# A change to a kernel

A Trainium2 kernel in Tile for eight cores. Each change is traced through the code before it is run; then its result is given, and at the end why.

## The inputs

From the reference program:

~~~python
kernel_name = 'mk_adj_resnorm_d2_adj_256_7b468e'
~~~

The reference program's inputs, by name, type and shape, before any split over the cores:

~~~text
x: bfloat16 [16, 1024, 256]
adj: bfloat16 [1024, 1024]
L0_gnn_para: bfloat16 [1, 256, 32, 32]
L0_gnn_kv_w: bfloat16 [256, 512]
L1_gnn_W1: bfloat16 [512, 256]
L1_gnn_b1: bfloat16 [512]
L1_gnn_g1: bfloat16 [512]
L1_gnn_be1: bfloat16 [512]
L1_gnn_W2: bfloat16 [256, 512]
L1_gnn_b2: bfloat16 [256]
L1_gnn_g2: bfloat16 [256]
L1_gnn_be2: bfloat16 [256]
~~~

## The kernel

This version passes the check below.

~~~python
import numpy as np
import concourse.bass as bass
from concourse import mybir
from concourse.libnrt import (
    PhysicalAddress,
    get_dma_mask_from_physical,
    logical_to_physical_core_id,
)
from concourse.masks import make_identity
BF = mybir.dt.bfloat16
F32 = mybir.dt.float32
ACT = mybir.ActivationFunctionType
OP = mybir.AluOpType
AX = mybir.AxisListType
ENG = mybir.EngineType
P = 128
NB = 2
N = 1024
NT = 8
C = 256
H = 512
HEADS = 4
HD = 64
EPS = 1e-5
ROWS = 16 * 1024
GROUPS = [list(range(8))]
PIECES = [1, 1] + [2] * 7
def input_shard_spec():
    return {"x": (("core_a", "core_b", "hbm"), None, None)}
class Filler:
    def __init__(self):
        self.gens = []
    def add(self, *gens):
        self.gens.extend(gens)
    def take(self, n):
        while n > 0 and self.gens:
            try:
                next(self.gens[0])
                n -= 1
            except StopIteration:
                self.gens.pop(0)
    def drain(self):
        self.take(10 ** 9)
def kernel(tc, ins, outs):
    nc = tc.nc
    x, adj = ins["x"], ins["adj"]
    para, kv_w = ins["L0_gnn_para"], ins["L0_gnn_kv_w"]
    W1, g1, be1 = ins["L1_gnn_W1"], ins["L1_gnn_g1"], ins["L1_gnn_be1"]
    W2, g2, be2 = ins["L1_gnn_W2"], ins["L1_gnn_g2"], ins["L1_gnn_be2"]
    out = outs[0]
    scale = float((1.0 + 1e-06) / (np.sqrt(HD) + 1e-06))
    with tc.sbuf_pool(name="const", bufs=1) as cp, \
         tc.sbuf_pool(name="work", bufs=2) as wp, \
         tc.sbuf_pool(name="pp", bufs=2) as pp, \
         tc.psum_pool(name="ps_s", bufs=2) as pss, \
         tc.psum_pool(name="ps_o", bufs=2) as pso, \
         tc.psum_pool(name="ps_g", bufs=2) as psg, \
         tc.manual_schedule(engines={ENG.PE, ENG.Activation, ENG.DVE, ENG.Pool}):
        xs = [cp.tile([P, NT, C], BF, name=f"xs{b}") for b in range(NB)]
        xT = [cp.tile([P, 2, N], BF, name=f"xT{b}") for b in range(NB)]
        kvw = cp.tile([P, 2, 512], BF, name="kvw")
        adjs = cp.tile([P, NT, N], BF, name="adjs")
        adjT = cp.tile([P, NT, N], BF, name="adjT")
        par = cp.tile([P, 2, N], BF, name="par")
        w1T = cp.tile([P, 2, H], BF, name="w1T")
        w2T = cp.tile([P, 4, C], BF, name="w2T")
        w2n = cp.tile([P, 2, H], BF, name="w2n")
        gb1 = cp.tile([P, 2, 4], BF, name="gb1")
        gb2 = cp.tile([P, 2, 2], BF, name="gb2")
        def load_xT(b, ct, eng):
            eng.dma_start_transpose(out=xT[b][:, ct, :], in_=x[b, :, ct * P:(ct + 1) * P])
        def load_x(b, eng):
            eng.dma_start(out=xs[b][:], in_=x[b].rearrange("(t p) c -> p t c", p=P))
        load_xT(0, 0, nc.sync)
        load_xT(0, 1, nc.sync)
        nc.scalar.dma_start(out=kvw[:], in_=kv_w.rearrange("(t p) c -> p t c", p=P))
        for i in range(4):
            nc.sync.dma_start(out=adjs[:, 2 * i:2 * i + 2, :], in_=adj[256 * i:256 * i + 256, :].rearrange("(t p) c -> p t c", p=P))
            if i == 0:
                load_x(0, nc.sync)
        nc.sync.dma_start(out=par[:], in_=para[0].rearrange("(t p) a b -> p t (a b)", p=P))
        load_xT(1, 0, nc.sync)
        load_xT(1, 1, nc.sync)
        load_x(1, nc.sync)
        for mt in range(NT):
            nc.sync.dma_start_transpose(out=adjT[:, mt, :], in_=adj[:, mt * P:(mt + 1) * P])
        for kt in range(2):
            nc.sync.dma_start_transpose(out=w1T[:, kt, :], in_=W1[:, kt * P:(kt + 1) * P])
        for ot in range(4):
            nc.sync.dma_start_transpose(out=w2T[:, ot, :], in_=W2[:, ot * P:(ot + 1) * P])
        nc.sync.dma_start(out=w2n[:], in_=W2.rearrange("(t p) c -> p t c", p=P))
        nc.sync.dma_start(out=gb1[:, 0, :], in_=g1.rearrange("(t p) -> p t", p=P))
        nc.sync.dma_start(out=gb1[:, 1, :], in_=be1.rearrange("(t p) -> p t", p=P))
        nc.sync.dma_start(out=gb2[:, 0, :], in_=g2.rearrange("(t p) -> p t", p=P))
        nc.sync.dma_start(out=gb2[:, 1, :], in_=be2.rearrange("(t p) -> p t", p=P))
        cmean = cp.tile([P, P], BF, name="cmean")
        nc.vector.memset(cmean[:], 1.0 / C)
        onesw = cp.tile([P, 512], BF, name="ones")
        ones = onesw[:, 0:P]
        nc.vector.memset(onesw[:], 1.0)
        mhalf = cp.tile([P, 8], F32, name="mhalf")
        nc.vector.memset(mhalf[:], -0.5)
        epst = cp.tile([P, 1], F32, name="epst")
        nc.vector.memset(epst[:], EPS)
        ident = cp.tile([P, P], BF, name="ident")
        make_identity(nc, ident[:])
        mones = cp.tile([P, 1], BF, name="mones")
        nc.vector.memset(mones[:], -1.0)
        kT = [cp.tile([P, 2, N], BF, name=f"kT{b}") for b in range(NB)]
        qT = [cp.tile([P, 2, N], BF, name=f"qT{b}") for b in range(NB)]
        v = [cp.tile([P, NT, HEADS, HD + 1], BF, name=f"v{b}") for b in range(NB)]
        wg = [cp.tile([P, NT, N], BF, name=f"wg{b}") for b in range(NB)]
        x1 = [cp.tile([P, NT, C], BF, name=f"x1{b}") for b in range(NB)]
        x1s = [xT[b][:].rearrange("p a (t c) -> p (a t) c", c=C) for b in range(NB)]
        agT = [cp.tile([P, 2, N], BF, name=f"agT{b}") for b in range(NB)]
        hT = [wg[0][:, 4 * b:4 * b + 4, :] for b in range(NB)]
        dinvb = cp.tile([P, N], F32, name="dinvb")
        dinv = cp.tile([P, NT], F32, name="dinv")
        dall = cp.tile([P, 16, 4], F32, name="dall")
        hstats = cp.tile([P, 4, 4, 6], F32, name="hstats")
        for b in range(NB):
            nc.gpsimd.memset(v[b][:, :, :, HD:HD + 1], 1.0)
        def gen():
            return psg.tile([P, 512], F32, name="gen", tag="gen")
        def keep_warm(n, cols):
            t = gen()
            for i in range(n):
                nc.tensor.matmul(t[:, 0:cols], lhsT=ones[:], rhs=onesw[:, 0:cols], start=True, stop=True)
        def bank_o():
            return pso.tile([P, 512], F32, name="o", tag="o")
        def banks_s():
            return pss.tile([P, 2, 512], F32, name="s", tag="s")
        later = []
        def defer(steps, fn):
            later.append([steps, fn])
            later.sort(key=lambda e: e[0])
        def tick():
            for e in later:
                e[0] -= 1
            while later and later[0][0] <= 0:
                later.pop(0)[1]()
        def cmean_rows(b, t):
            for q in range(2):
                for ct in range(2):
                    nc.tensor.matmul(t[q], lhsT=cmean[:], rhs=xT[b][:, ct, q * 512:(q + 1) * 512], start=(ct == 0), stop=(ct == 1))
        def cmean_cols(b):
            cnp = gen()
            for nt in range(NT):
                for ct in range(2):
                    nc.tensor.matmul(cnp[:, nt:nt + 1], lhsT=xT[b][:, ct, nt * P:(nt + 1) * P], rhs=cmean[:, 0:1], start=(ct == 0), stop=(ct == 1))
            return cnp
        def cmean_cols_out(cnp):
            cn = wp.tile([P, NT], F32, name="cn")
            nc.vector.tensor_scalar(out=cn[:], in0=cnp[:, 0:NT], scalar1=-0.5, scalar2=None, op0=OP.mult)
            return cn
        def wg_tanh(b, nt, cm, cn):
            th = wp.tile([P, N], BF, name="th", bufs=6)
            nc.scalar.activation(th[:], cm, ACT.Tanh, bias=cn[:, nt:nt + 1], scale=0.5)
            return th
        def wg_rest(b, nt, th, eng):
            ti = th[:].bitcast(mybir.dt.uint16)
            nc.vector.tensor_scalar(out=ti, in0=ti, scalar1=0x7FFF, scalar2=None, op0=OP.bitwise_and)
            nc.vector.tensor_scalar(out=th[:], in0=th[:], scalar1=-1.0, scalar2=1.0, op0=OP.mult, op1=OP.add)
            eng.tensor_tensor(out=wg[b][:, nt, :], in0=th[:], in1=adjs[:, nt, :], op=OP.mult)
        def k_group(b, ct, q):
            t = gen()
            for k in range(2):
                nc.tensor.matmul(t[:], lhsT=kvw[:, k, ct * P:(ct + 1) * P], rhs=xT[b][:, k, q * 512:(q + 1) * 512], start=(k == 0), stop=(k == 1))
            return t, kT[b][:, ct, q * 512:(q + 1) * 512]
        def k_proj(b, cts):
            for ct in cts:
                for q in range(2):
                    t, dst = k_group(b, ct, q)
                    yield
                    nc.vector.tensor_copy(dst, t[:])
                    yield
        def v_group(b, n2):
            t = gen()
            for j in range(2):
                nt = 2 * n2 + j
                for k in range(2):
                    nc.tensor.matmul(t[:, j * 256:(j + 1) * 256], lhsT=xT[b][:, k, nt * P:(nt + 1) * P], rhs=kvw[:, k, 256:512], start=(k == 0), stop=(k == 1))
            return v[b][:, 2 * n2:2 * n2 + 2, :, 0:HD], t[:].rearrange("p (j h d) -> p j h d", j=2, h=HEADS)
        def v_proj(b):
            for n2 in range(NT // 2):
                dst, t = v_group(b, n2)
                yield
                nc.vector.tensor_copy(dst, t)
                yield
        cs = cp.tile([P, 2, NT], F32, name="cs")
        def col_sums(i, src):
            t = gen()
            for mt in range(NT):
                for k in range(NT):
                    nc.tensor.matmul(t[:, mt:mt + 1], lhsT=src[:, k, mt * P:(mt + 1) * P], rhs=ones[:, 0:1], start=(k == 0), stop=(i == 0 and k == NT - 1))
                if i:
                    nc.tensor.matmul(t[:, mt:mt + 1], lhsT=diags[:, mt, :], rhs=mones[:], start=False, stop=True)
                if mt % 2:
                    yield
            nc.vector.tensor_copy(cs[:, i, :], t[:, 0:NT])
        diags = cp.tile([P, NT, P], BF, name="diags")
        def diagonals():
            for t in range(NT):
                nc.gpsimd.tensor_tensor(out=diags[:, t, :], in0=adjs[:, t, t * P:(t + 1) * P], in1=ident[:], op=OP.mult)
        def add_identity():
            for mt in range(NT):
                dg = adjT[:, mt, mt * P:(mt + 1) * P]
                nc.gpsimd.tensor_tensor(out=dg, in0=dg, in1=ident[:], op=OP.add)
        def deg_pow():
            ds2 = wp.tile([P, NT], F32, name="dsum2")
            nc.vector.scalar_tensor_tensor(out=ds2[:], in0=cs[:, 0, :], scalar=1.0, in1=cs[:, 1, :], op0=OP.add, op1=OP.add)
            nc.gpsimd.tensor_tensor(out=dinv[:], in0=ds2[:], in1=mhalf[:, 0:NT], op=OP.pow)
            defer(4, deg_dia)
        dias = [[cp.tile([P, P], BF, name=f"dg{t}{i}") for i in range(2)] for t in range(NT)]
        def deg_dia():
            hi = wp.tile([P, NT], BF, name="dhi")
            nc.vector.tensor_copy(hi[:], dinv[:])
            lo = wp.tile([P, NT], F32, name="dlo")
            nc.vector.tensor_tensor(out=lo[:], in0=dinv[:], in1=hi[:], op=OP.subtract)
            hi32 = wp.tile([P, NT], F32, name="dhi32")
            nc.vector.tensor_copy(hi32[:], hi[:])
            for t in range(NT):
                for i, src in enumerate((hi32, lo)):
                    nc.gpsimd.tensor_scalar(out=dias[t][i][:], in0=ident[:], scalar1=src[:, t:t + 1], scalar2=None, op0=OP.mult)
        def deg_rows():
            for half in range(2):
                bc = gen()
                for j in range(4):
                    for i in range(2):
                        nc.tensor.matmul(bc[:, j * P:(j + 1) * P], lhsT=ones[:], rhs=dias[half * 4 + j][i][:], start=(i == 0), stop=(i == 1))
                    if j % 2:
                        yield
                nc.vector.tensor_copy(dinvb[:, half * 512:(half + 1) * 512], bc[:])
        def once(fn):
            fn()
            return
            yield
        def q_out(b, ct, q, t):
            sl = qT[b][:, ct, q * 512:(q + 1) * 512]
            gp = wp.tile([P, 512], BF, name="gp")
            nc.vector.tensor_tensor(out=gp[:], in0=t, in1=par[:, ct, q * 512:(q + 1) * 512], op=OP.mult)
            nc.vector.tensor_scalar(out=sl, in0=gp[:], scalar1=0.0, scalar2=None, op0=OP.max)
        def g_fill(b, qs):
            for q in qs:
                for ct in range(2):
                    t = gen()
                    for k in range(NT):
                        nc.tensor.matmul(t[:], lhsT=xs[b][:, k, ct * P:(ct + 1) * P], rhs=wg[b][:, k, q * 512:(q + 1) * 512], start=(k == 0), stop=(k == NT - 1))
                        yield
                    q_out(b, ct, q, t[:])
        def pv_pieces(b, q, ct, p, tail=False):
            for hh in range(2):
                h = 2 * ct + hh
                o = bank_o()[:, 0:4 * (HD + 1)].rearrange("p (t d) -> p t d", t=4)
                for qt in range(4):
                    for kt in range(NT):
                        nc.tensor.matmul(o[:, qt, :], lhsT=p[:, kt, hh, qt * P:(qt + 1) * P], rhs=v[b][:, kt, h, :], start=(kt == 0), stop=(kt == NT - 1))
                    if qt < 3:
                        yield
                d = dall[:, (b * 2 + q) * 4 + h, :].unsqueeze(2)
                rc = wp.tile([P, 4, 1], F32, name="rc")
                nc.vector.tensor_copy(d, o[:, :, HD:HD + 1])
                nc.vector.reciprocal(rc[:], d)
                nc.vector.tensor_tensor(out=x1[b][:, q * 4:(q + 1) * 4, h * HD:(h + 1) * HD], in0=o[:, :, 0:HD], in1=rc[:].to_broadcast([P, 4, HD]), op=OP.mult)
                if ct == 1 and hh == 1:
                    ln1(b, q, tail)
                yield
        def ln1(b, q, tail):
            ts = slice(4 * q, 4 * q + 4)
            a = x1[b]
            nc.vector.tensor_tensor(out=a[:, ts, :], in0=a[:, ts, :], in1=xs[b][:, ts, :], op=OP.add)
            st = wp.tile([P, 4, 6], F32, name="st")
            mv = wp.tile([P, 4, 2], F32, name="mv")
            for t in range(4):
                nc.vector.bn_stats(st[:, t, :], a[:, 4 * q + t, :])
            for t in range(4):
                nc.vector.bn_aggr(mv[:, t, :], st[:, t, :])
            ve = wp.tile([P, 4], F32, name="ve")
            nc.vector.tensor_scalar(out=ve[:], in0=mv[:, :, 1], scalar1=EPS, scalar2=None, op0=OP.add)
            r = wp.tile([P, 4], F32, name="rl")
            nc.gpsimd.tensor_tensor(out=r[:], in0=ve[:], in1=mhalf[:, 0:4], op=OP.pow)
            if tail:
                tail_apply(b, q, mv, r)
            else:
                defer(3, lambda: apply_ln1(b, q, mv, r))
        def apply_ln1(b, q, mv, r):
            a = x1[b]
            if (b, q) == (0, 0):
                for t in range(4):
                    tt = 4 * q + t
                    nc.gpsimd.tensor_scalar(out=a[:, tt, :], in0=a[:, tt, :], scalar1=mv[:, t, 0:1], scalar2=r[:, t:t + 1], op0=OP.subtract, op1=OP.mult)
                return
            r2 = wp.tile([P, 4], F32, name="r2")
            nc.vector.tensor_tensor(out=r2[:], in0=r[:], in1=dinv[:, 4 * q:4 * q + 4], op=OP.mult)
            for t in range(4):
                tt = 4 * q + t
                nc.vector.tensor_scalar(out=x1s[b][:, tt, :], in0=a[:, tt, :], scalar1=mv[:, t, 0:1], scalar2=r2[:, t:t + 1], op0=OP.subtract, op1=OP.mult)
            for t in range(4):
                tt = 4 * q + t
                nc.gpsimd.tensor_scalar(out=a[:, tt, :], in0=a[:, tt, :], scalar1=mv[:, t, 0:1], scalar2=r[:, t:t + 1], op0=OP.subtract, op1=OP.mult)
        def scale_x1(b, q):
            for tt in range(4 * q, 4 * q + 4):
                nc.vector.tensor_scalar(out=x1s[b][:, tt, :], in0=x1[b][:, tt, :], scalar1=dinv[:, tt:tt + 1], scalar2=None, op0=OP.mult)
        def tail_apply(b, q, mv, r):
            apply_ln1(b, q, mv, r)
        def agg_out(b, dt, q, t):
            sl = slice(q * 512, (q + 1) * 512)
            nc.vector.tensor_tensor(out=agT[b][:, dt, sl], in0=t, in1=dinvb[:, sl], op=OP.mult)
        def agg_mm(b, dt, q, k, t):
            nc.tensor.matmul(t, lhsT=x1s[b][:, k, dt * P:(dt + 1) * P], rhs=adjT[:, k, q * 512:(q + 1) * 512], start=(k == 0), stop=(k == NT - 1))
        def agg(b, q):
            ts = [gen(), gen()]
            for half in range(2):
                for dt in range(2):
                    for k in range(4 * half, 4 * half + 4):
                        agg_mm(b, dt, q, k, ts[dt][:])
                        yield
                    if half:
                        agg_out(b, dt, q, ts[dt][:])
        def lin1(b, q, banks):
            sl = slice(q * 512, (q + 1) * 512)
            for ot in range(4):
                t = banks[ot % len(banks)]()
                for k in range(2):
                    nc.tensor.matmul(t[:], lhsT=w1T[:, k, ot * P:(ot + 1) * P], rhs=agT[b][:, k, sl], start=(k == 0), stop=(k == 1))
                    yield
                if b == 1 or ot % 2:
                    nc.scalar.copy(hT[b][:, ot, sl], t[:])
                else:
                    nc.vector.tensor_copy(hT[b][:, ot, sl], t[:])
                nc.vector.bn_stats(hstats[:, ot, b * 2 + q, :], t[:])
        keep_warm(32, P)
        fill = Filler()
        cm0 = banks_s()
        cmean_rows(0, [cm0[:, 0, :], cm0[:, 1, :]])
        cn0 = cmean_cols_out(cmean_cols(0))
        gq0, gq1 = banks_s(), [bank_o(), bank_o()]
        gt = {(0, 0): gq0[:, 0, :], (1, 0): gq0[:, 1, :], (0, 1): gq1[0][:], (1, 1): gq1[1][:]}
        pool_nt = (1, 3, 5)
        order = [0, 2, 1, 4, 3, 6, 5, 7]
        kgs = [(0, 0), (0, 1)]
        cm0f = cm0[:].rearrange("p a f -> p (a f)")
        done = 0
        for nt in range(NT):
            kg = k_group(0, *kgs[nt]) if nt < 2 else None
            wg_rest(0, nt, wg_tanh(0, nt, cm0f, cn0), nc.gpsimd if nt in pool_nt else nc.vector)
            if kg:
                nc.scalar.copy(kg[1], kg[0][:])
            if nt == 7:
                cn1p = cmean_cols(1)
                cmt = [gen(), gen()]
                cmean_rows(1, [t[:] for t in cmt])
                cn1 = wp.tile([P, NT], F32, name="cn")
                nc.scalar.activation(cn1[:], cn1p[:, 0:NT], ACT.Copy, scale=-0.5)
                cm1 = wp.tile([P, N], F32, name="cm1", bufs=1)
                for q in range(2):
                    nc.scalar.copy(cm1[:, q * 512:(q + 1) * 512], cmt[q][:])
            if nt >= 2:
                for k in order[:NT if nt == NT - 1 else nt - 1][done:]:
                    for q in range(2):
                        for ct in range(2):
                            nc.tensor.matmul(gt[ct, q], lhsT=xs[0][:, k, ct * P:(ct + 1) * P], rhs=wg[0][:, k, q * 512:(q + 1) * 512], start=(done == 0), stop=(done == NT - 1))
                    done += 1
                if nt < 5:
                    keep_warm(2, 512)
            if nt == 1:
                keep_warm(5, 512)
        for n2 in range(4):
            vg = v_group(0, n2)
            nc.scalar.copy(*vg)
        diagonals()
        for q in range(2):
            for ct in range(2):
                q_out(0, ct, q, gt[ct, q])
        fill.add(k_proj(0, [1]), col_sums(0, adjs), k_proj(1, [0, 1]), v_proj(1), col_sums(1, adjT), g_fill(1, [0]), once(add_identity), once(deg_pow), g_fill(1, [1]), deg_rows())
        units = [(b, q, ct) for b in range(NB) for q in range(2) for ct in range(2)]
        prev = None
        tanh_at = {2 * i: i for i in range(NT)}
        for u, (b, q, ct) in enumerate(units):
            p = pp.tile([P, NT, 2, 512], BF, name="p")
            for kt in range(NT):
                s = banks_s()
                for hh in range(2):
                    nc.tensor.matmul(s[:, hh, :], lhsT=kT[b][hh * HD:(hh + 1) * HD, ct, kt * P:(kt + 1) * P],
                                     rhs=qT[b][hh * HD:(hh + 1) * HD, ct, q * 512:(q + 1) * 512], start=True, stop=True)
                nc.scalar.activation(p[:, kt, :, :], s[:], ACT.Exp, scale=scale)
                step = u * NT + kt
                if step in tanh_at:
                    nt = tanh_at[step]
                    th = wg_tanh(1, nt, cm1[:], cn1)
                    defer(3, lambda nt=nt, th=th: wg_rest(1, nt, th, nc.gpsimd))
                if step == 34:
                    fill.drain()
                    scale_x1(0, 0)
                if step == 38:
                    fill.add(agg(0, 0), lin1(0, 0, [gen]), agg(0, 1), lin1(0, 1, [gen]))
                tick()
                if prev is not None:
                    next(prev)
                fill.take(2)
            prev = pv_pieces(b, q, ct, p, tail=(u == 7))
        fill.drain()
        for _ in prev:
            pass
        aq = [banks_s(), banks_s()]
        for q in range(2):
            for dt in range(2):
                for k in range(4):
                    agg_mm(1, dt, q, k, aq[q][:, dt, :])
        for q in range(2):
            for dt in range(2):
                for k in range(4, NT):
                    agg_mm(1, dt, q, k, aq[q][:, dt, :])
            for dt in range(2):
                agg_out(1, dt, q, aq[q][:, dt, :])
        fill.add(lin1(1, 0, [gen, bank_o]), lin1(1, 1, [gen, bank_o]))
        fill.drain()
        keep_warm(18, 512)
        mv1 = cp.tile([P, 4, 2], F32, name="mv1")
        for ot in range(4):
            nc.vector.bn_aggr(mv1[:, ot, :], hstats[:, ot, :, :])
        def moments_out(name, mv, w):
            snd = cp.tile([P, 2 * w], F32, name="snd" + name)
            msq = cp.tile([P, w], F32, name="msq" + name)
            nc.vector.scalar_tensor_tensor(out=msq[:], in0=mv[:, :, 0], scalar=0.125, in1=mv[:, :, 0], op0=OP.mult, op1=OP.mult)
            nc.vector.tensor_scalar(out=snd[:, 0:w], in0=mv[:, :, 0], scalar1=0.125, scalar2=None, op0=OP.mult)
            nc.vector.scalar_tensor_tensor(out=snd[:, w:2 * w], in0=mv[:, :, 1], scalar=0.125, in1=msq[:], op0=OP.mult, op1=OP.add)
            return snd
        snd1 = moments_out("1", mv1, 4)
        rcv1 = cp.tile([P, 8, 8], F32, name="rcv1")
        with tc.collective(replica_groups=GROUPS, shared_outs=[rcv1[:]], sems=1) as cc:
            (recv,) = cc.sems
            inc = cc.remote_dma_broadcast_einops(rcv1[:], snd1[:], remote_sem=recv, repeat="R p f -> S p R f")
            cc.wait_inc(recv, inc, acquire=[rcv1[:]])
        def moments(name, rcv, w, gamma, beta, neg):
            mom = cp.tile([P, 2 * w], F32, name="mom" + name)
            nc.vector.tensor_reduce(out=mom[:], in_=rcv[:].rearrange("p r f -> p f r"), axis=AX.X, op=OP.add)
            m2 = cp.tile([P, w], F32, name="m2" + name)
            nc.vector.tensor_tensor(out=m2[:], in0=mom[:, 0:w], in1=mom[:, 0:w], op=OP.mult)
            var = cp.tile([P, w], F32, name="var" + name)
            nc.vector.tensor_tensor(out=var[:], in0=mom[:, w:2 * w], in1=m2[:], op=OP.subtract)
            sd = cp.tile([P, w], F32, name="sd" + name)
            nc.scalar.activation(sd[:], var[:], ACT.Sqrt, bias=epst[:])
            rs_ = cp.tile([P, w], F32, name="rs" + name)
            nc.vector.reciprocal(rs_[:], sd[:])
            sc = cp.tile([P, w], F32, name="sc" + name)
            nc.vector.tensor_tensor(out=sc[:], in0=rs_[:], in1=gamma, op=OP.mult)
            ms = cp.tile([P, w], F32, name="ms" + name)
            nc.vector.tensor_tensor(out=ms[:], in0=mom[:, 0:w], in1=sc[:], op=OP.mult)
            sh = cp.tile([P, w], F32, name="sh" + name)
            a, b_ = (ms[:], beta) if neg else (beta, ms[:])
            nc.vector.tensor_tensor(out=sh[:], in0=a, in1=b_, op=OP.subtract)
            return sc, sh
        sc1, nb1 = moments("1", rcv1, 4, gb1[:, 0, :], gb1[:, 1, :], True)
        t1 = cp.tile([P, 4], F32, name="t1")
        nc.vector.tensor_scalar(out=t1[:], in0=nb1[:], scalar1=-1.0, scalar2=None, op0=OP.mult)
        def relu1(b, q):
            sl = slice(q * 512, (q + 1) * 512)
            for ot in (0, 2, 1, 3):
                a = hT[b][:, ot, sl]
                if ot < 2:
                    nc.vector.tensor_scalar(out=a, in0=a, scalar1=sc1[:, ot:ot + 1], scalar2=nb1[:, ot:ot + 1], op0=OP.mult, op1=OP.max)
                else:
                    nc.scalar.activation(a, a, ACT.Relu, bias=t1[:, ot:ot + 1], scale=sc1[:, ot:ot + 1])
        bqs = [(b, q) for b in range(NB) for q in range(2)]
        ostats = cp.tile([P, 2, 4, 6], F32, name="ostats")
        relu1(0, 0)
        for i, (b, q) in enumerate(bqs):
            if i < 3:
                relu1(*bqs[i + 1])
            for ct in range(2):
                t = [gen, bank_o][ct]()
                for n, ot in enumerate((0, 2, 1, 3)):
                    nc.tensor.matmul(t[:], lhsT=w2T[:, ot, ct * P:(ct + 1) * P], rhs=hT[b][:, ot, q * 512:(q + 1) * 512], start=(n == 0), stop=(n == 3))
                nc.vector.bn_stats(ostats[:, ct, i, :], t[:])
        mv2 = cp.tile([P, 2, 2], F32, name="mvo")
        for ct in range(2):
            nc.vector.bn_aggr(mv2[:, ct, :], ostats[:, ct, :, :])
        snd2 = moments_out("2", mv2, 2)
        keep_warm(12, 512)
        rcv2 = cp.tile([P, 8, 4], F32, name="rcv2")
        with tc.collective(replica_groups=GROUPS, shared_outs=[rcv2[:]], sems=1) as cc:
            (recv,) = cc.sems
            inc = cc.remote_dma_broadcast_einops(rcv2[:], snd2[:], remote_sem=recv, repeat="R p f -> S p R f")
            cc.wait_inc(recv, inc, acquire=[rcv2[:]])
        sc2, sh2 = moments("2", rcv2, 2, gb2[:, 0, :], gb2[:, 1, :], False)
        d2 = [[cp.tile([P, P], BF, name=f"d2{i}{ct}") for ct in range(2)] for i in range(2)]
        for i, src in enumerate((sc2, sh2)):
            for ct in range(2):
                if ct:
                    nc.scalar.activation(d2[i][ct][:], ident[:], ACT.Copy, scale=src[:, ct:ct + 1])
                else:
                    nc.vector.tensor_scalar(out=d2[i][ct][:], in0=ident[:], scalar1=src[:, ct:ct + 1], scalar2=None, op0=OP.mult)
        w2s = cp.tile([P, 4, C], BF, name="w2s")
        wps = [gen(), gen()]
        for ot in range(4):
            for ct in range(2):
                nc.tensor.matmul(wps[ot // 2][:, (ot % 2) * C + ct * P:(ot % 2) * C + (ct + 1) * P], lhsT=w2n[:, ct, ot * P:(ot + 1) * P], rhs=d2[0][ct][:], start=True, stop=True)
        for i in range(2):
            (nc.scalar.copy if i else nc.vector.tensor_copy)(w2s[:, 2 * i:2 * i + 2, :], wps[i][:].rearrange("p (o c) -> p o c", o=2))
        ev3 = pp.tile([P, NT, N], BF, name="p")
        every = [wg[1], adjs, adjT, ev3]
        ov = out.rearrange("(r b) (t p) c -> p r b t c", b=NB, p=P)
        i0s = [sum(PIECES[:k]) for k in range(len(PIECES))]
        def place(k):
            b, t0 = divmod(i0s[k], NT)
            return b, slice(t0, t0 + PIECES[k]), PIECES[k]
        def norm_a(k):
            b, ts, w = place(k)
            bank = (gen, bank_o, gen, bank_o, banks_s, banks_s)[k % 6]()
            z = (bank[:, 0, :] if k % 6 > 3 else bank[:]).rearrange("p (j c) -> p j c", j=2)
            for t in range(w):
                nt = ts.start + t
                first = t % 2 == 0
                last = t % 2 == 1 or t == w - 1
                nc.tensor.matmul(z[:, t, :], lhsT=ident[:], rhs=x1[b][:, nt, :], start=first, stop=False)
                for ct in range(2):
                    nc.tensor.matmul(z[:, t, ct * P:(ct + 1) * P], lhsT=ones[:], rhs=d2[1][ct][:], start=False, stop=False)
                for ot in range(4):
                    nc.tensor.matmul(z[:, t, :], lhsT=hT[b][:, ot, nt * P:(nt + 1) * P], rhs=w2s[:, ot, :], start=False, stop=(last and ot == 3))
            st = wp.tile([P, 4, 6], F32, name="st2")
            mv = wp.tile([P, 4, 2], F32, name="mv2")
            for t in range(w):
                nc.vector.bn_stats(st[:, t, :], z[:, t, :])
            for t in range(w):
                nc.vector.bn_aggr(mv[:, t, :], st[:, t, :])
            sd = wp.tile([P, 4], F32, name="sdf")
            nc.scalar.activation(sd[:, 0:w], mv[:, 0:w, 1], ACT.Sqrt, bias=epst[:])
            return z, mv, sd
        def norm_b(k, z, mv, sd):
            b, ts, w = place(k)
            y = wp.tile([P, 2, C], BF, name="y", bufs=4)
            r = wp.tile([P, 4], F32, name="rf")
            nc.vector.reciprocal(r[:, 0:w], sd[:, 0:w])
            for t in range(w):
                if (ts.start + t) % 2:
                    nb = wp.tile([P, 1], F32, name="nbf")
                    nc.vector.scalar_tensor_tensor(out=nb[:], in0=mv[:, t, 0:1], scalar=-1.0, in1=r[:, t:t + 1], op0=OP.mult, op1=OP.mult)
                    nc.scalar.activation(y[:, t, :], z[:, t, :], ACT.Identity, bias=nb[:], scale=r[:, t:t + 1])
                else:
                    nc.vector.tensor_scalar(out=y[:, t, :], in0=z[:, t, :], scalar1=mv[:, t, 0:1], scalar2=r[:, t:t + 1], op0=OP.subtract, op1=OP.mult)
            return y
        spots = [divmod(i0 * C, N) for i0 in i0s]
        def send(cc, k, y):
            b, ts, w = place(k)
            buf, off = every[spots[k][0]], spots[k][1]
            dst = buf[:, :, off:off + w * C]
            yf = y[:, 0:w, :].rearrange("p t c -> p (t c)")
            for arm in tc.SwitchCoreId([ENG.Pool, ENG.SP], n=512):
                base = arm.logical - arm.logical % 8
                phys = [logical_to_physical_core_id(base + r, arm.node_id_4) for r in range(8)]
                masks = [get_dma_mask_from_physical(phys[r], phys[0]) for r in range(8)]
                rank = arm.logical % 8
                if rank == 0:
                    if k == 0:
                        cc.wait_entry_barrier(synchronizes=[])
                    nc.sync.dma_start(out=ov[:, 0, b, ts], in_=y[:, 0:w, :])
                    cc.wait_inc(cc.sems[k], sum(bin(m).count("1") for m in masks[1:]), acquire=[dst])
                    for t in range(w):
                        nc.sync.dma_start(out=ov[:, 1:8, b, ts.start + t], in_=dst[:, 1:8, t * C:(t + 1) * C])
                else:
                    to = PhysicalAddress.from_phys(phys[0])
                    cc.remote_dma(buf[:, rank, off:off + w * C], yf, remote_sem=cc.sems[k], pid=to.pnc, routing_id=to.rid,
                                  dma_engine_mask=masks[rank])
        with tc.collective(replica_groups=GROUPS, shared_outs=[e[:] for e in every], sems=len(PIECES)) as cc:
            a = norm_a(0)
            for k in range(len(PIECES)):
                ahead = norm_a(k + 1) if k + 1 < len(PIECES) else None
                send(cc, k, norm_b(k, *a))
                a = ahead
~~~

## The check

Each version is built for the chip and then run in the instruction-level simulator with its race detector on. The run must end, and the outputs must be finite and agree with the reference within bounds. A version can fail by a data race, a semaphore race, a deadlock, NaN or inf, wrong values, a read of memory that it has not written, or a refusal by the build. The simulator fills memory that was never written with NaN and refuses most reads of bytes that still belong to an earlier tile. Tile gives a tile its slot at its first write; tiles of one tag take their slots in the order in which the code first writes them, while other ready work may be reordered; a deadlock over slots is found when the kernel is built. The race detector takes semaphore waits and drains, with what follows from them, as order. Queue order serves between TensorE's matmuls and transposes, except in the row-tile case below; on another engine it does not order a compute instruction's write after an earlier compute instruction's read, whatever the distance. It also counts as data races, when nothing orders them, two engines on one PSUM bank and 32-partition quadrant, reads included; two matmuls from different row tiles of one tiling mode into one bank and quadrant; and two Pool instructions in which different Q7 cores both read or both write the same 16 partitions, the cores being counted from each operand's start partition. A wait on an engine's compute instruction covers its earlier compute instructions. Most reads of SBUF or PSUM bytes last written under another tensor's name are refused, padding included.

## Change 1, to the kernel above

~~~diff
--- before.py
+++ after.py
@@ -24,7 +24,7 @@
 EPS = 1e-5
 ROWS = 16 * 1024
 GROUPS = [list(range(8))]
-PIECES = [1, 1] + [2] * 7
+PIECES = [1] * 4 + [2] * 6
 def input_shard_spec():
     return {"x": (("core_a", "core_b", "hbm"), None, None)}
 class Filler:
@@ -73,7 +73,7 @@
             eng.dma_start(out=xs[b][:], in_=x[b].rearrange("(t p) c -> p t c", p=P))
         load_xT(0, 0, nc.sync)
         load_xT(0, 1, nc.sync)
-        nc.scalar.dma_start(out=kvw[:], in_=kv_w.rearrange("(t p) c -> p t c", p=P))
+        nc.sync.dma_start(out=kvw[:], in_=kv_w.rearrange("(t p) c -> p t c", p=P))
         for i in range(4):
             nc.sync.dma_start(out=adjs[:, 2 * i:2 * i + 2, :], in_=adj[256 * i:256 * i + 256, :].rearrange("(t p) c -> p t c", p=P))
             if i == 0:
@@ -111,7 +111,6 @@
         v = [cp.tile([P, NT, HEADS, HD + 1], BF, name=f"v{b}") for b in range(NB)]
         wg = [cp.tile([P, NT, N], BF, name=f"wg{b}") for b in range(NB)]
         x1 = [cp.tile([P, NT, C], BF, name=f"x1{b}") for b in range(NB)]
-        x1s = [xT[b][:].rearrange("p a (t c) -> p (a t) c", c=C) for b in range(NB)]
         agT = [cp.tile([P, 2, N], BF, name=f"agT{b}") for b in range(NB)]
         hT = [wg[0][:, 4 * b:4 * b + 4, :] for b in range(NB)]
         dinvb = cp.tile([P, N], F32, name="dinvb")
@@ -202,10 +201,15 @@
         def diagonals():
             for t in range(NT):
                 nc.gpsimd.tensor_tensor(out=diags[:, t, :], in0=adjs[:, t, t * P:(t + 1) * P], in1=ident[:], op=OP.mult)
-        def add_identity():
+        def scale_adj():
             for mt in range(NT):
                 dg = adjT[:, mt, mt * P:(mt + 1) * P]
                 nc.gpsimd.tensor_tensor(out=dg, in0=dg, in1=ident[:], op=OP.add)
+                a = adjT[:, mt, :]
+                if mt % 2:
+                    defer(2 * mt, lambda mt=mt, a=a: nc.vector.scalar_tensor_tensor(out=a, in0=a, scalar=dinv[:, mt:mt + 1], in1=dinvb[:], op0=OP.mult, op1=OP.mult))
+                else:
+                    nc.gpsimd.scalar_tensor_tensor(out=a, in0=a, scalar=dinv[:, mt:mt + 1], in1=dinvb[:], op0=OP.mult, op1=OP.mult)
         def deg_pow():
             ds2 = wp.tile([P, NT], F32, name="dsum2")
             nc.vector.scalar_tensor_tensor(out=ds2[:], in0=cs[:, 0, :], scalar=1.0, in1=cs[:, 1, :], op0=OP.add, op1=OP.add)
@@ -221,7 +225,7 @@
             nc.vector.tensor_copy(hi32[:], hi[:])
             for t in range(NT):
                 for i, src in enumerate((hi32, lo)):
-                    nc.gpsimd.tensor_scalar(out=dias[t][i][:], in0=ident[:], scalar1=src[:, t:t + 1], scalar2=None, op0=OP.mult)
+                    nc.vector.tensor_scalar(out=dias[t][i][:], in0=ident[:], scalar1=src[:, t:t + 1], scalar2=None, op0=OP.mult)
         def deg_rows():
             for half in range(2):
                 bc = gen()
@@ -268,46 +272,34 @@
         def ln1(b, q, tail):
             ts = slice(4 * q, 4 * q + 4)
             a = x1[b]
-            nc.vector.tensor_tensor(out=a[:, ts, :], in0=a[:, ts, :], in1=xs[b][:, ts, :], op=OP.add)
             st = wp.tile([P, 4, 6], F32, name="st")
             mv = wp.tile([P, 4, 2], F32, name="mv")
-            for t in range(4):
+            ve = wp.tile([P, 4], F32, name="ve")
+            r = wp.tile([P, 4], F32, name="rl")
+            def add():
+                nc.vector.tensor_tensor(out=a[:, ts, :], in0=a[:, ts, :], in1=xs[b][:, ts, :], op=OP.add)
+            def stats(t):
                 nc.vector.bn_stats(st[:, t, :], a[:, 4 * q + t, :])
-            for t in range(4):
-                nc.vector.bn_aggr(mv[:, t, :], st[:, t, :])
-            ve = wp.tile([P, 4], F32, name="ve")
-            nc.vector.tensor_scalar(out=ve[:], in0=mv[:, :, 1], scalar1=EPS, scalar2=None, op0=OP.add)
-            r = wp.tile([P, 4], F32, name="rl")
-            nc.gpsimd.tensor_tensor(out=r[:], in0=ve[:], in1=mhalf[:, 0:4], op=OP.pow)
-            if tail:
-                tail_apply(b, q, mv, r)
-            else:
-                defer(3, lambda: apply_ln1(b, q, mv, r))
-        def apply_ln1(b, q, mv, r):
-            a = x1[b]
-            if (b, q) == (0, 0):
+            def aggr():
                 for t in range(4):
-                    tt = 4 * q + t
-                    nc.gpsimd.tensor_scalar(out=a[:, tt, :], in0=a[:, tt, :], scalar1=mv[:, t, 0:1], scalar2=r[:, t:t + 1], op0=OP.subtract, op1=OP.mult)
-                return
-            r2 = wp.tile([P, 4], F32, name="r2")
-            nc.vector.tensor_tensor(out=r2[:], in0=r[:], in1=dinv[:, 4 * q:4 * q + 4], op=OP.mult)
-            for t in range(4):
+                    nc.vector.bn_aggr(mv[:, t, :], st[:, t, :])
+                nc.vector.tensor_scalar(out=ve[:], in0=mv[:, :, 1], scalar1=EPS, scalar2=None, op0=OP.add)
+                nc.gpsimd.tensor_tensor(out=r[:], in0=ve[:], in1=mhalf[:, 0:4], op=OP.pow)
+            def apply(t):
                 tt = 4 * q + t
-                nc.vector.tensor_scalar(out=x1s[b][:, tt, :], in0=a[:, tt, :], scalar1=mv[:, t, 0:1], scalar2=r2[:, t:t + 1], op0=OP.subtract, op1=OP.mult)
-            for t in range(4):
-                tt = 4 * q + t
-                nc.gpsimd.tensor_scalar(out=a[:, tt, :], in0=a[:, tt, :], scalar1=mv[:, t, 0:1], scalar2=r[:, t:t + 1], op0=OP.subtract, op1=OP.mult)
-        def scale_x1(b, q):
-            for tt in range(4 * q, 4 * q + 4):
-                nc.vector.tensor_scalar(out=x1s[b][:, tt, :], in0=x1[b][:, tt, :], scalar1=dinv[:, tt:tt + 1], scalar2=None, op0=OP.mult)
-        def tail_apply(b, q, mv, r):
-            apply_ln1(b, q, mv, r)
+                nc.vector.tensor_scalar(out=a[:, tt, :], in0=a[:, tt, :], scalar1=mv[:, t, 0:1], scalar2=r[:, t:t + 1], op0=OP.subtract, op1=OP.mult)
+            todo = [add] + [lambda t=t: stats(t) for t in range(4)] + [aggr] + [lambda t=t: apply(t) for t in range(4)]
+            when = [0, 1, 1, 2, 2, 3, 5, 5, 6, 6]
+            for n, fn in zip(when, todo):
+                if tail:
+                    fn()
+                else:
+                    defer(n + 1, fn)
         def agg_out(b, dt, q, t):
             sl = slice(q * 512, (q + 1) * 512)
-            nc.vector.tensor_tensor(out=agT[b][:, dt, sl], in0=t, in1=dinvb[:, sl], op=OP.mult)
+            (nc.vector.tensor_copy if dt else nc.scalar.copy)(agT[b][:, dt, sl], t)
         def agg_mm(b, dt, q, k, t):
-            nc.tensor.matmul(t, lhsT=x1s[b][:, k, dt * P:(dt + 1) * P], rhs=adjT[:, k, q * 512:(q + 1) * 512], start=(k == 0), stop=(k == NT - 1))
+            nc.tensor.matmul(t, lhsT=x1[b][:, k, dt * P:(dt + 1) * P], rhs=adjT[:, k, q * 512:(q + 1) * 512], start=(k == 0), stop=(k == NT - 1))
         def agg(b, q):
             ts = [gen(), gen()]
             for half in range(2):
@@ -329,7 +321,7 @@
                 else:
                     nc.vector.tensor_copy(hT[b][:, ot, sl], t[:])
                 nc.vector.bn_stats(hstats[:, ot, b * 2 + q, :], t[:])
-        keep_warm(32, P)
+        keep_warm(26, P)
         fill = Filler()
         cm0 = banks_s()
         cmean_rows(0, [cm0[:, 0, :], cm0[:, 1, :]])
@@ -346,33 +338,26 @@
             wg_rest(0, nt, wg_tanh(0, nt, cm0f, cn0), nc.gpsimd if nt in pool_nt else nc.vector)
             if kg:
                 nc.scalar.copy(kg[1], kg[0][:])
-            if nt == 7:
-                cn1p = cmean_cols(1)
-                cmt = [gen(), gen()]
-                cmean_rows(1, [t[:] for t in cmt])
-                cn1 = wp.tile([P, NT], F32, name="cn")
-                nc.scalar.activation(cn1[:], cn1p[:, 0:NT], ACT.Copy, scale=-0.5)
-                cm1 = wp.tile([P, N], F32, name="cm1", bufs=1)
-                for q in range(2):
-                    nc.scalar.copy(cm1[:, q * 512:(q + 1) * 512], cmt[q][:])
             if nt >= 2:
                 for k in order[:NT if nt == NT - 1 else nt - 1][done:]:
                     for q in range(2):
                         for ct in range(2):
                             nc.tensor.matmul(gt[ct, q], lhsT=xs[0][:, k, ct * P:(ct + 1) * P], rhs=wg[0][:, k, q * 512:(q + 1) * 512], start=(done == 0), stop=(done == NT - 1))
                     done += 1
-                if nt < 5:
-                    keep_warm(2, 512)
             if nt == 1:
                 keep_warm(5, 512)
-        for n2 in range(4):
-            vg = v_group(0, n2)
-            nc.scalar.copy(*vg)
+        cn1p = cmean_cols(1)
+        cmt = [cm0[:, q, :] for q in range(2)]
+        cmean_rows(1, cmt)
+        cn1 = wp.tile([P, NT], F32, name="cn")
+        nc.scalar.activation(cn1[:], cn1p[:, 0:NT], ACT.Copy, scale=-0.5)
+        cm1 = wp.tile([P, N], F32, name="cm1", bufs=1)
+        nc.scalar.copy(cm1[:], cm0f)
         diagonals()
         for q in range(2):
             for ct in range(2):
                 q_out(0, ct, q, gt[ct, q])
-        fill.add(k_proj(0, [1]), col_sums(0, adjs), k_proj(1, [0, 1]), v_proj(1), col_sums(1, adjT), g_fill(1, [0]), once(add_identity), once(deg_pow), g_fill(1, [1]), deg_rows())
+        fill.add(v_proj(0), k_proj(0, [1]), col_sums(0, adjs), k_proj(1, [0, 1]), v_proj(1), col_sums(1, adjT), once(deg_pow), g_fill(1, [0]), deg_rows(), once(scale_adj), g_fill(1, [1]))
         units = [(b, q, ct) for b in range(NB) for q in range(2) for ct in range(2)]
         prev = None
         tanh_at = {2 * i: i for i in range(NT)}
@@ -389,15 +374,13 @@
                     nt = tanh_at[step]
                     th = wg_tanh(1, nt, cm1[:], cn1)
                     defer(3, lambda nt=nt, th=th: wg_rest(1, nt, th, nc.gpsimd))
-                if step == 34:
+                if step == 42:
                     fill.drain()
-                    scale_x1(0, 0)
-                if step == 38:
                     fill.add(agg(0, 0), lin1(0, 0, [gen]), agg(0, 1), lin1(0, 1, [gen]))
                 tick()
                 if prev is not None:
                     next(prev)
-                fill.take(2)
+                fill.take(2 if step < 22 else 1 if step < 42 else 3 if step % 5 == 0 else 2)
             prev = pv_pieces(b, q, ct, p, tail=(u == 7))
         fill.drain()
         for _ in prev:
@@ -565,6 +548,6 @@
         with tc.collective(replica_groups=GROUPS, shared_outs=[e[:] for e in every], sems=len(PIECES)) as cc:
             a = norm_a(0)
             for k in range(len(PIECES)):
-                ahead = norm_a(k + 1) if k + 1 < len(PIECES) else None
+                ahead = norm_a(k + 1) if 0 < k < len(PIECES) - 1 else None
                 send(cc, k, norm_b(k, *a))
-                a = ahead
+                a = ahead if k else norm_a(1)
~~~

### Trace

1. Hunks in order.
 - `PIECES` becomes `[1] * 4 + [2] * 6`: piece count, semaphores, `spots`, `norm_a` banks.
 - `kvw` load moves to the sync queue.
 - `x1s` (a view of `xT`) is removed.
 - `add_identity` becomes `scale_adj`: adds the identity to `adjT`, then multiplies each `adjT[:, mt, :]` by `dinv` and `dinvb`; even mt on Pool at once, odd mt on VectorE through `defer(2 * mt, ...)`.
 - `dias` are made on VectorE.
 - `ln1` is split into ten deferred steps and normalises `x1` in place; `agg_out` is a plain copy; `agg_mm` reads `x1`.
 - `keep_warm` counts drop; `cmean_rows(1)` reuses `cm0`; `v` of batch 0 moves into the filler; the filler list is reordered.
 - Drain and `agg` start move to step 42, with a new `take` rate.
 - `norm_a(1)` is issued after `send` 0.

2. Pieces. The sum is 4 + 12 = 16. `i0s` = 0, 1, 2, 3, 4, 6, 8, 10, 12, 14; none straddles 8. `spots` run from (0,0), (0,256), (0,512), (0,768), (1,0), (1,512) to (3,512), where 512 + 2·256 = 1024 fits. `sems=len(PIECES)` gives 10. For w = 1, t = 0 is both `first` and `last`, so start and stop are set. In the loop, k = 0 has `ahead` None, then `a = norm_a(1)`; k = 1 makes `norm_a(2)`; k = 8 makes `norm_a(9)`; k = 9 makes none. Each piece is computed once, before its `norm_b`. This closes.

3. `kvw` on sync is a plain DMA, written under the same name before `k_group`. With `x1s` gone, no remaining line names it: `apply_ln1`, `scale_x1` and `agg_mm` lost their uses. Closed.

4. `cm0` reuse. `cmean_rows(1, cmt)` writes both banks of `cm0` after the eighth `wg_tanh` read them, with a tracked dependence on one tile. `cm1` is then copied out of `cm0f`, the same two-bank shape that the tanh reads. The two `ps_s` slots hold `cm0` and `gq0`; the first score tile needs one of them free, and `cm0` waits only on that earlier-queued copy. No cycle.

5. Filler yields. `v_proj(0)` 8, `k_proj(0,[1])` 4, `col_sums(0)` 4, `k_proj(1)` 8, `v_proj(1)` 8, `col_sums(1)` 4: total 36. `once` yields none. `g_fill(1,[0])` 16, `deg_rows` 4, `scale_adj` none, `g_fill(1,[1])` 16. Steps 0 to 21 take 2 each, 44 yields in all; steps 22 to 41 take 1.
 - `v[0]` is complete after step 3; its first reader is `pv_pieces` at step 8.
 - `kT[0]` ct = 1 is complete after step 5 and needed at step 8.
 - `deg_pow` runs in the take of step 18; `deg_dia`, deferred 4, runs at step 22. `deg_rows` starts at step 30, after it.
 - `qT[1]` for q = 0 is finished by step 30 and needed at step 32.
 All of these close.

6. When does `scale_adj` run? Yields before it: 36 + 16 + 4 = 56, so it runs while the 57th is sought. Step 22 gives the 45th, so the 57th comes at step 34. The last `dinvb` copy happens just ahead of it in that same take, so Pool's even tiles read finished `dinv` and `dinvb`. `fill.take` follows `tick()` within a step, so the first decrement is at step 35. The odd tiles run at 34 + 2, 34 + 6, 34 + 10 and 34 + 14: mt = 1 at step 36, mt = 3 at 40, mt = 5 at 44, mt = 7 at 48.

7. Is `x1[0]` normalised before `agg(0, 0)` reads it? Rows of q = 1 come from unit 3, whose eighth `next(prev)` is at step 39, where `ln1` defers its steps. `apply` with `when` 5, 5, 6, 6 is deferred 6 and 7, so tiles 4 and 5 are normalised at step 45 and tiles 6 and 7 at step 46. `agg(0, 0)` is added at step 42. Takes: 42: 2, 43: 2, 44: 2, 45: 3 (45 % 5 == 0), 46: 2, 47: 2. Its first 8 yields are k = 0..3 for dt 0 and dt 1. The ninth, k = 4 of dt 0, falls at step 45 after that step's `tick()`; k = 5 and 6 fall at step 46; k = 7 at step 47. Each `x1` tile is ready in time. Closed.

8. Is `adjT` scaled before the same matmuls? k = 1 and 3 are read at steps 42 and 43, after 36 and 40. k = 5 is read at step 46, after 44. k = 7 of dt 0 is the twelfth yield; cumulative takes are 11 after step 46 and 13 after step 47, so it is issued at step 47. The scaling of mt = 7 is issued at step 48. The `fill.drain()` of step 42 drains generators only; it never calls `tick()`, so it does not bring the deferred scaling forward. The matmul with `rhs=adjT[:, k, q * 512:(q + 1) * 512]` at k = 7, dt = 0, q = 0 therefore precedes the write in the code. Tile makes the later VectorE write wait for that read, which preserves the old value: no race, but the tile holds the adjacency plus identity without `dinv[m]·dinvb[n]`.

9. Size of the effect. The old `agg_out` multiplied by `dinvb`; the new one is `(nc.vector.tensor_copy if dt else nc.scalar.copy)`, so nothing scales that partial sum later. One eighth of the contraction enters without both degree^-0.5 factors, for channels 0 to 127 and nodes 0 to 511 of batch 0, on every core. With degrees summed over 1024 nodes in each direction, that share would outweigh the other seven. It flows through `lin1` into `hT` and `hstats`, so the shared batch statistics are wrong too. dt = 1 reads k = 7 at step 49 (16th yield: 13 by 47, 15 by 48), after the scaling. Batch 1 and q = 1 come later.

10. Other places. `nc.gpsimd.scalar_tensor_tensor` has SBUF operands only, each core on its own 16 partitions, scalar `[P,1]` fp32; the Trainium skill does not say that Pool lacks it. The `dias` on VectorE use fp32 pointer scalars in SBUF. `agg_out` on ScalarE reads PSUM and writes SBUF, which is legal. `ln1` of (1, 0) at step 55 finishes by step 62; the tail one runs its list at once. `add` and `stats` keep their order by stable sort. Space shrinks slightly with `r2` gone.

11. Weighing. The piece loop, the PSUM reuse and the `x1` timing hold. The deferral of mt = 7 lands one step after its first reader, on every schedule, since Tile makes the later VectorE write wait for that read. Values stay finite and every byte read was written. The forecast is wrong values; the lesser risk is a build refusal of the Pool instruction.

Verdict before the run: it gives wrong values (chance of passing: 4 in 100).

### Result

The version was refused by the build.

~~~text
ValueError: I-1127: Engine Pool is invalid for TensorScalarPtr instruction. Must be DVE. A scalar_tensor_tensor runs only on the Vector engine (DVE), and the compiler refuses the program. Use nc.vector.scalar_tensor_tensor
~~~

## Trying a fix

The message refuses a `TensorScalarPtr` on Pool: `scalar_tensor_tensor` runs only on VectorE. The only such call is the even-mt branch of `scale_adj`, added by the change; trace step 10 had cleared it. A repair can form the same product on a permitted engine. VectorE does so in one instruction, with one rounding to BF; splitting it into two Pool instructions would round in between or need a scratch tile. Behind the refusal lies the fault of step 8. The 57th filler yield is sought at step 34, so `defer(2 * mt, ...)` scales mt = 7 at step 48, but `agg(0, 0)` reads k = 7 at 47. The write must be issued first. `defer(mt, ...)` puts the odd tiles at steps 35, 37, 39 and 41, before `agg` is even added at 42, while leaving the filler order and take rates alone.

~~~diff
--- before.py
+++ after.py
@@ -208,7 +208,7 @@
                 a = adjT[:, mt, :]
                 if mt % 2:
-                    defer(2 * mt, lambda mt=mt, a=a: nc.vector.scalar_tensor_tensor(out=a, in0=a, scalar=dinv[:, mt:mt + 1], in1=dinvb[:], op0=OP.mult, op1=OP.mult))
-                else:
-                    nc.gpsimd.scalar_tensor_tensor(out=a, in0=a, scalar=dinv[:, mt:mt + 1], in1=dinvb[:], op0=OP.mult, op1=OP.mult)
+                    defer(mt, lambda mt=mt, a=a: nc.vector.scalar_tensor_tensor(out=a, in0=a, scalar=dinv[:, mt:mt + 1], in1=dinvb[:], op0=OP.mult, op1=OP.mult))
+                else:
+                    nc.vector.scalar_tensor_tensor(out=a, in0=a, scalar=dinv[:, mt:mt + 1], in1=dinvb[:], op0=OP.mult, op1=OP.mult)
         def deg_pow():
             ds2 = wp.tile([P, NT], F32, name="dsum2")
~~~

Every `scalar_tensor_tensor` is now on VectorE. The even tiles are scaled at step 34, after both `dinvb` copies, and mt = 7 at step 41, before any `agg` matmul. No tile or semaphore is added, and VectorE waits only on Pool additions written earlier, so no cycle arises. What remains is a fault hidden by the refusal: the extra BF rounding of the scaled adjacency against the bounds, or the reordered piece loop. Both look sound, so a pass is likely. Chance of passing: 87 in 100.

The patched version passed the check.

The run confirms that the build accepts `scale_adj` on VectorE and that the values agree; the patched version was not run on a chip. The `defer(mt, ...)` line was not tested alone. The patch cures the fault and gives up Pool's share of the scaling. The forecast's "VectorE waits only on Pool additions written earlier" is false: those writes also follow TensorE's reads of `adjT` in `col_sums(1, adjT)`. Those reads are written earlier too, so no cycle arises.

## Why change 1 failed

An engine may be given only an instruction that it has, wherever the operands lie; this rule comes from the build's message. Before the change Pool's share of the compute was `memset`, `tensor_tensor` and `tensor_scalar`, besides `make_identity`, and `agg_out` applied `dinvb` on VectorE.

The second fault's rule is that Tile keeps a read written before a write on the old value. Before the change `dinvb` was applied after the sum and `dinv` went into `x1s`, so no deferred scaling of `adjT` could come late.

On a chip. The build refuses this version, so no program exists and nothing reaches a chip.

The trace in hindsight. Step 10 went wrong. It let the Pool call through because its operands are in SBUF and no rule against it had been met. Operand memory does not show that an engine has the instruction. The printed code gave a warning: all other `scalar_tensor_tensor` calls are on `nc.vector`. Step 11 then ranked the refusal below wrong values, though a build refusal comes before any run. Step 10 also gave a wrong reason for a right result: `add` stays before `stats` because it is deferred 1 and they are deferred 2 and 3, so no tie is left to a stable sort.

Steps 6 to 8 recount correctly: 56 yields, `scale_adj` at step 34, mt = 7 scaled at step 48, its dt = 0 reader at step 47. No run showed that second fault by itself, since the refusal hid it. The patched version lacks it: mt = 7 is scaled at step 41, and `agg` starts at 42.

To carry over. When a change puts a call on another engine, check that this engine has that very instruction, not only that it can reach the operands; `scalar_tensor_tensor` runs only on VectorE. Do this before tracing timing, since the build refuses first.
